# A change to a kernel

A Trainium2 kernel in raw Bass. Each change is traced through the code before it is run; then its result is given, and at the end why.

## The inputs

From the reference program:

~~~python
kernel_name = 'mk_sandwich_d1_jaxref_r4_07a4d1'
_drawn_inputs = setup_inputs
def setup_inputs(seed: int=0):
    np.random.seed(seed)
    _w = jnp.asarray
    def _L0_attn_setup():
        import jax, jax.numpy as jnp
        import numpy as np
        from jax import lax
        BLOCK_LEN = 128
        NEG_INF = -1000000000.0
        key = jax.random.key(seed)
        ks = jax.random.split(key, 8)
        N, L, Dm = (2, 2048, 1024)
        W, H, dh = (256, 16, 64)
        s = lambda fan: 1.0 / np.sqrt(fan)
        return {'inputs': jax.random.normal(ks[0], (N, L, Dm), jnp.float32), 'conv_w': jax.random.normal(ks[1], (3, Dm, 3 * W), jnp.float32) * s(3 * Dm), 'conv_b': jnp.zeros((3 * W,), jnp.float32), 'wq': jax.random.normal(ks[2], (W, H, dh), jnp.float32) * s(W), 'bq': jnp.zeros((H, dh), jnp.float32), 'wk': jax.random.normal(ks[3], (W, H, dh), jnp.float32) * s(W), 'bk': jnp.zeros((H, dh), jnp.float32), 'wv': jax.random.normal(ks[4], (W, H, dh), jnp.float32) * s(W), 'bv': jnp.zeros((H, dh), jnp.float32), 'wo': jax.random.normal(ks[5], (H, dh, W), jnp.float32) * s(H * dh), 'bo': jnp.zeros((W,), jnp.float32), 'proj_w': jax.random.normal(ks[6], (W, Dm), jnp.float32) * s(W), 'proj_b': jnp.zeros((Dm,), jnp.float32)}
    _L0_attn_in = _L0_attn_setup()
    def _L0_ffn_setup():
        import jax, jax.numpy as jnp
        import numpy as np
        LORA_R = 16
        SCALE = 16.0 / np.sqrt(16.0)
        NUM_EXPERTS = 4
        TOP_K = 2
        IN_F = 1024
        OUT_F = 1024
        key = jax.random.key(seed)
        k_x, k_a, k_b, k_r = jax.random.split(key, 4)
        x = jax.random.normal(k_x, (2, 512, IN_F), dtype=jnp.float32)
        A = jax.random.normal(k_a, (NUM_EXPERTS, LORA_R, IN_F), dtype=jnp.float32) * (1.0 / np.sqrt(IN_F))
        B = jax.random.normal(k_b, (NUM_EXPERTS, OUT_F, LORA_R), dtype=jnp.float32) * 0.02
        Wr = jax.random.normal(k_r, (NUM_EXPERTS, IN_F), dtype=jnp.float32) * 0.02
        return {'x': x, 'A': A, 'B': B, 'Wr': Wr}
    _L0_ffn_in = _L0_ffn_setup()
    _d = {'L0_attn_inputs': _L0_attn_in['inputs'], 'L0_attn_conv_w': _L0_attn_in['conv_w'], 'L0_attn_conv_b': _L0_attn_in['conv_b'], 'L0_attn_wq': _L0_attn_in['wq'], 'L0_attn_bq': _L0_attn_in['bq'], 'L0_attn_wk': _L0_attn_in['wk'], 'L0_attn_bk': _L0_attn_in['bk'], 'L0_attn_wv': _L0_attn_in['wv'], 'L0_attn_bv': _L0_attn_in['bv'], 'L0_attn_wo': _L0_attn_in['wo'], 'L0_attn_bo': _L0_attn_in['bo'], 'L0_attn_proj_w': _L0_attn_in['proj_w'], 'L0_attn_proj_b': _L0_attn_in['proj_b'], 'L0_ffn_A': _L0_ffn_in['A'], 'L0_ffn_B': _L0_ffn_in['B'], 'L0_ffn_Wr': _L0_ffn_in['Wr']}
    _x0 = _d['L0_attn_inputs']
    _d['L0_attn_inputs'] = jax.random.normal(jax.random.fold_in(jax.random.key(seed), 1), (4, 512, 1024), dtype=_x0.dtype)
    del _x0
    return _d
def setup_inputs(seed=0):
    import zlib
    import numpy as np
    out = dict(_drawn_inputs(seed))
    spreads = {'L0_attn_conv_b': (0.0, 0.1),
     'L0_attn_bq': (0.0, 0.1),
     'L0_attn_bk': (0.0, 0.1),
     'L0_attn_bv': (0.0, 0.1),
     'L0_attn_bo': (0.0, 0.1),
     'L0_attn_proj_b': (0.0, 0.1)}
    factors = {}
    for name, (base, spread) in spreads.items():
        noise = np.random.default_rng([zlib.crc32(name.encode()), seed]).standard_normal(out[name].shape)
        drawn = base * np.exp(spread * noise) if base else spread * noise
        out[name] = jnp.asarray(drawn.astype(out[name].dtype))
    for name, factor in factors.items():
        out[name] = (out[name] * factor).astype(out[name].dtype)
    return out
~~~

## The kernel

This version passes the check below. Parts that the changes do not touch are left out, as marked.

~~~python
import concourse.bass as bass
from concourse import mybir
from contextlib import ExitStack
F32 = mybir.dt.float32
I32 = mybir.dt.int32
F32R = mybir.dt.float32r
ALU = mybir.AluOpType
ACT = mybir.ActivationFunctionType
AX = mybir.AxisListType
P = 128
NB, L, D = 4, 512, 1024
TB = L // P
KD = D // P
# ... lines 14 to 23 left out
E, R = 4, 16
ER = E * R
# ... lines 26 to 34 left out
HALVES = KD // HALF
SLOTS = FILT * HALVES
ALL = NC * SLOTS
RAW_SLOTS, SPLIT_SLOTS = 4, 7
SUM_LEAD = 1
SUMS = 3
LOW_ON_DVE_FIRST = {1, 2, 5, 8, 11, 12, 15, 19, 20, 21, 23, 25, 29, 35, 36, 37, 40, 42, 46, 47}
LEAD, SLOW_LEAD, KEEP_LEAD = 5, 3, 2
# ... lines 43 to 60 stand in the diff
TURNS = {3: (0, 1), 4: (2, 3), 5: (4, 5), 6: (6,), 7: (7,)}
def slot_order(b, turn):
# ... lines 63 to 67 left out
def side(b):
    if b < 0:
        return {28 + 2 * t: [("load_x", (1, t))] for t in range(TB)}
    plan = {}
# ... lines 72 to 99 left out
CHUNKS = chunk_names()
# ... lines 101 to 111 left out
LOADED = [k for k, name in enumerate(CHUNKS) if not is_summed(name) and not is_whole(k)]
# ... lines 113 to 118 left out
def low_on_dve(k):
# ... lines 120 to 122 left out
    _, b, c, j, half = name
    turn = C_ORDER.index(c)
    return turn * SLOTS + slot_order(b, turn).index((j, half)) in LOW_ON_DVE_FIRST
class Plan:
    def __init__(self):
# ... lines 128 to 130 left out
        self.bank, self.drain = {}, {}
# ... lines 132 to 134 left out
    def put(self, *stage):
        self.stages.append(stage)
        self.known.add(stage)
    def at(self, name):
        return [s[1:] for s in self.stages if s[0] == name]
    def later(self, ticks, step):
        self.pending.append((self.clock + ticks, step))
    def tick(self):
        self.clock += 1
        due = [p for p in self.pending if p[0] <= self.clock]
        self.pending = [p for p in self.pending if p[0] > self.clock]
        for _, step in due:
            step()
# ... lines 148 to 150 left out
    def take(self, use, kind, *freed):
        turns = self.turns[kind]
        n = len(turns)
        turns.append(freed)
        self.bank[use] = kind, n % 2, turns[n - 2] if n >= 2 else None
    def drained(self, use, kind):
        self.drain[use] = self.turns[kind][-2:]
    def load_chunks(self):
# ... lines 159 to 161 left out
        while self.loaded < len(LOADED):
# ... lines 163 to 166 left out
            if n >= RAW_SLOTS and CHUNKS[LOADED[n - RAW_SLOTS]][:2] == ("conv", 0):
                _, _, c, _, half = CHUNKS[LOADED[n - RAW_SLOTS]]
# ... lines 169 to 212 left out
    def conv(self, b, turn, slot):
        c = C_ORDER[turn]
        if slot == 0 and turn == 1:
            self.drained(("conv", b), "stream")
# ... lines 217 to 224 left out
        for kt in range(KW):
# ... lines 226 to 242 left out
    def project_wo(self, b, h):
        if h == 0:
            self.drained(("project_wo", b), "side")
        self.use_chunk("wo", b, h)
        self.put("project_wo", b, h)
    def project_out(self, b, kinds=("side",) * TB):
        for t, kind in enumerate(kinds):
            for n in range(2):
# ... lines 251 to 253 left out
                self.put("project_out", b, t, n)
                self.put("proj_bias", b, t, n)
    def norm2(self, b, t0, n):
        self.std("ln2", b, t0, n)
    def norm3(self, b, t0, n):
        self.std("ln3", b, t0, n)
    def lora_turn(self, b, t):
        for half in range(2):
# ... lines 262 to 270 stand in the diff
    def lora_out(self, b, t0, n, kinds=("side", "turn")):
        for t, kind in zip(range(t0, t0 + n), kinds):
            for j in range(2):
                self.take(("lora_out", b, t, j), kind, "ln4", b, t, j)
        self.put("lora_out", b, t0, n)
        self.std("ln4", b, t0, n)
    def conv_chunks(self, b, a, z):
        plan = side(b - 1)
# ... lines 279 to 283 left out
    def step(self, stage, *args):
        steps = {
            "project_out": self.project_out, "norm2": self.norm2, "norm3": self.norm3, "lora_turn": self.lora_turn,
            "lora_mid": self.lora_mid, "turn_mid": self.turn_mid, "lora_out": self.lora_out,
        }
        if stage in steps:
            steps[stage](*args)
        else:
            self.put(stage, *args)
    def make(self):
        put = self.put
# ... lines 295 to 305 left out
        for kt in range(KD):
# ... lines 307 to 315 left out
            elif kt == 0:
                self.split_chunks(1)
        put("x_hi", 0, KD - 1)
        put("x_lo", 0, KD - 1)
# ... lines 320 to 325 stand in the diff
            done = 0
# ... lines 327 to 341 stand in the diff
                    self.project_wo(b, i - LAG)
                turns, before = TURNS.get(i, ()) if more else (), TURNS.get(i - 1, ()) if more else ()
# ... lines 344 to 386 left out
                if i == 0 and b and more:
                    for t in (TB - 2, TB - 1):
                        put("load_x", b + 1, t)
                if more and i in FILL:
                    self.conv_chunks(b + 1, done, done + FILL[i])
                    done += FILL[i]
            put("finish_wo", b)
# ... lines 394 to 403 stand in the diff
        self.sem, self.count, self.raised = sem, {e: i + 1 for i, e in enumerate(events)}, 0
    def __call__(self, *event):
        return self.sem, self.count[event]
    def __contains__(self, event):
        return event in self.count
    def now(self, *event):
        self.raised += 1
        assert self.count[event] == self.raised, event
        return self.sem, 1
# ... lines 413 to 422 left out
        self.engine, self.seen = engine, {}
    def wait_ge(self, sem, value):
        if self.seen.get(sem.name, 0) < value:
            self.engine.wait_ge(sem, value)
            self.seen[sem.name] = value
def build(nc, x, conv_w, wq, wk, wv, wo, proj_w, biases, proj_b, aw, b_t, out):
    with ExitStack() as ctx:
        def sb(name, shape, dt=F32):
            return ctx.enter_context(nc.sbuf_tensor(name, shape, dt))
        def sem(name):
            return ctx.enter_context(nc.semaphore(name))
        ident = sb("ident", [P, P])
# ... lines 435 to 440 left out
        aw_sb = sb("aw_sb", [P, KD, ER + E])
# ... lines 442 to 461 left out
        o_lo = sb("o_lo", [P, L], F32R)
        po_hi = sb("po_hi", [P, KW, L], F32R)
        po_lo = sb("po_lo", [P, KW, L], F32R)
        work = [sb(f"work{t}", [P, D]) for t in range(TB)]
        y = [v[:, t, :] for t in range(TB)]
        x3_t = prob_t[:, :, :].rearrange("p g (k n) -> p (g k) n", n=P)
# ... lines 468 to 473 left out
        norms = {}
        for name in ("ln1", "ln2", "ln3", "ln4"):
            norms[name] = (sb(name + "_mv", [P, TB, 2]), sb(name + "_r", [P, TB]), sb(name + "_nmr", [P, TB]))
# ... lines 477 to 483 stand in the diff
        rank = sb("rank", [P, TB, E])
        gtop = sb("gtop", [P, TB])
# ... lines 486 to 492 stand in the diff
        conv_banks = [bank[2:4], bank[0:2]]
        banks_of = {"stream": bank[0:2], "v": bank[2:4], "turn": bank[4:6], "side": bank[6:8]}
        kept_pairs = nc.dram_tensor("kept_pairs", (len(KEPT), P, 2, CHUNK), F32, kind="Internal").ap()
        plan = Plan()
        stages, at = plan.stages, plan.at
# ... lines 498 to 512 left out
        tiles = lambda name: [(b, t) for b, t0, n in at(name) for t in range(t0, t0 + n)]
# ... lines 514 to 516 left out
        chunk_used = Signal(sem("chunk_used"), plan.over)
# ... lines 518 to 522 left out
        proj_part = Signal(sem("proj_part"), [s for s in at("project_out") if s[1] < TB - 1])
        x3_turned = Signal(sem("x3_turned"), tiles_by_half("lora_turn"))
# ... lines 525 to 530 stand in the diff
        split_high = Signal(sem("split_high"), at("split"))
        m12_out = Signal(sem("m12_out"), at("conv_out"))
        c_high = Signal(sem("c_high"), at("conv_split"))
        v_out = Signal(sem("v_out"), at("project_v"))
        q_out = Signal(sem("q_out"), [(b, h) for b, h, j in at("project_qk") if j == 0])
# ... lines 536 to 542 stand in the diff
        moe_done = Signal(sem("moe_done"), tiles("out_shift"))
        lora_high = Signal(sem("lora_high"), [(i,) for i in range(2)])
        stats_done = Signal(sem("stats_done"), [
            e for s in stages for e in {
                "x_stats": lambda b, t: [("ln1", b, t)],
                "proj_bias": lambda b, t, n: [("ln2", b, t, n)],
                "x1_stats": lambda b, t0, n: [("ln3", b, t) for t in range(t0, t0 + n)],
                "lora_out": lambda b, t0, n: [("ln4", b, t, j) for t in range(t0, t0 + n) for j in range(2)],
            }.get(s[0], lambda *a: [])(*s[1:])])
        std_steps = Signal(sem("std_steps"), [s + (i,) for s in at("std") for i in range(3 + 3 * NEWTON_STEPS + (s[0] == "ln4"))])
# ... lines 553 to 566 left out
        rtotal_done = Signal(sem("rtotal_done"), at("normalise"))
        prob_t_full = Signal(sem("prob_t_full"), heads("turn_prob"))
# ... lines 569 to 574 stand in the diff
        shifted = Signal(sem("shifted"), at("gates"))
        mid2_full = Signal(sem("mid2_full"), at("gates"))
        ln4_added = Signal(sem("ln4_added"), [(b, t, j) for b, t in tiles("out_scale") for j in range(2)])
# ... lines 578 to 583 stand in the diff
        split_low_pool = Signal(sem("split_low_pool"), [(k,) for (k,) in at("split") if not low_on_dve(k)])
        m12_summed = Signal(sem("m12_summed"), [s + (i,) for s in at("conv_out") for i in range(2)])
# ... lines 586 to 589 left out
        s_tap1 = [[sem(f"s_tap1_{i}_{h}") for h in range(HALVES)] for i in range(2)]
        s_small, s_lora = sem("s_small"), sem("s_lora")
# ... lines 592 to 595 left out
        for stage, *a in stages:
# ... lines 597 to 606 left out
            elif stage == "load_x":
                work_full.expect(s_work[a[1]], "x", *a)
            elif stage == "load_residual":
                work_full.expect(s_work[a[1]], "residual", *a)
            elif stage == "store":
                for t in (a[1], a[1] + 1):
                    stored.expect(s_out[t], a[0], t)
        x_scaled = lambda b, t: x_scaled_act(b, t) if t < TB // 2 else x_scaled_dve(b, t)
# ... lines 615 to 620 stand in the diff
        proj_done = lambda b, t, n: proj_part(b, t, n) if t < TB - 1 else chunk_used(NUMBER["proj", b, n, KW - 1])
        c_turn = lambda c: C_ORDER.index(c)
        norm_done = lambda norm, b, t: next(std_done(*s[:3]) for s in at("std") if s[:2] == (norm, b) and s[2] <= t < s[2] + s[3])
        mid_ready = lambda b, t: next(mid_t_full(*s) for s in at("turn_mid") if s[0] == b and s[1] <= t < s[1] + s[2])
# ... lines 625 to 631 stand in the diff
            def take(use):
                kind, i, freed = plan.bank[use]
                if freed:
                    w.wait_ge(*bank_free(*freed))
                return banks_of[kind][i]
            def drained(use):
                for freed in plan.drain[use]:
# ... lines 639 to 651 left out
            def turn_x(b, kt):
                w.wait_ge(*ident_steps("full"))
                dst = take(("turn_x", b, kt))
# ... lines 655 to 658 left out
            def set_up():
                w.wait_ge(s_small, 3 * 16)
            def conv(b, turn, slot):
# ... lines 662 to 671 left out
                acc = (outer_bank[:, 0:L2], inner_bank[:, 0:L2], m2_bank[:, L2:L], m3_bank[:, L2:L])[j]
# ... lines 673 to 680 left out
            def project_v(b, n, t):
                if n == 0 and t == 0:
                    w.wait_ge(*conv_added(b, NC - 2))
                acc = take(("project_v", b, n, t))
# ... lines 685 to 694 left out
            def project_qk(b, h, j):
# ... lines 696 to 698 left out
                acc = take(("project_qk", b, h, j))
# ... lines 700 to 721 left out
            def turn_prob(b, h):
                for g in range(2):
                    dst = take(("turn_prob", b, h, g))
# ... lines 725 to 728 left out
            def attend(b, h):
                acc = take(("attend", b, h))
# ... lines 731 to 747 left out
            def project_out(b, t, n):
                acc = take(("project_out", b, t, n))
                toks = slice(t * P, (t + 1) * P)
                for kt in range(KW):
                    k, wh, wl = use_chunk("proj", b, n, kt)
                    w.wait_ge(*po_low_done(b, kt))
                    ins = mm3(acc[:, :], po_hi[:, kt, toks], po_lo[:, kt, toks], wh[:, :], wl[:, :], kt == 0, kt == KW - 1)
                    if t == TB - 1:
                        ins.then_inc(*chunk_used.now(k))
# ... lines 757 to 775 stand in the diff
                for i in range(n):
                    ins = pe.transpose(dst[:, i * P:(i + 1) * P], mid2[:, t0 + i, :].bitcast(F32), ident[:, :])
                ins.then_inc(*mid_turned.now(b, t0, n))
            def lora_out(b, t0, n):
                w.wait_ge(*mid_ready(b, t0))
                w.wait_ge(*lora_low(1))
                for t in range(t0, t0 + n):
                    for j in range(2):
                        acc = take(("lora_out", b, t, j))
                        cols = slice(j * 512, (j + 1) * 512)
                        pe.matmul(acc[:, :], mid_t[:, t, :], lora_b[0][:, cols], start=True, stop=False)
                        pe.matmul(acc[:, :], mid_t[:, t, :], lora_b[1][:, cols], start=False, stop=True).then_inc(*delta.now(b, t, j))
# ... lines 788 to 794 stand in the diff
                    run[stage](*args)
        def scalar_program(act):
            w = Waits(act)
            def scale_row(norm, b, t, dst, src):
                _, rr, nmr = norms[norm]
                w.wait_ge(*norm_done(norm, b, t))
                return act.activation(dst, src, ACT.Identity, bias=nmr[:, t:t + 1], scale=rr[:, t:t + 1])
            def scale_x(b, t):
                if t < TB // 2:
                    scale_row("ln1", b, t, work[t][:, :], work[t][:, :]).then_inc(*x_scaled_act.now(b, t))
            def small_on_act():
                w.wait_ge(s_small, 3 * 16)
            def copy_x(b, kt):
                w.wait_ge(*x_turned(b, kt))
                if b or kt >= 2:
                    w.wait_ge(*filt_pool(*back(KD, b, kt, 2)))
                    w.wait_ge(*filt_dve(*back(KD, b, kt, 2)))
                dst = banks_of["turn"][plan.bank["turn_x", b, kt][1]]
                act.activation(xt[kt % 2][:, 1:L + 1], dst[:, :], ACT.Copy).then_inc(*xt_full.now(b, kt))
# ... lines 814 to 846 left out
            def conv_split(b, turn):
# ... lines 848 to 850 left out
                elif b:
                    w.wait_ge(*v_full(b - 1, 1, TB - 1))
                w.wait_ge(*conv_added(b, turn))
                act.activation(c_hi[:, c, :], conv_out, ACT.Copy).then_inc(*c_high.now(b, turn))
            def project_v(b, n, t):
# ... lines 856 to 862 stand in the diff
                    kind, i, _ = plan.bank["project_qk", b, h, j]
                    w.wait_ge(*qk_done(b, h, 0))
                    if h:
                        w.wait_ge(*scored(b, h - 1, 1))
                    act.activation(q_t[:, :], banks_of[kind][i][:, :], ACT.Identity, bias=head_bias(0, h)).then_inc(*q_out.now(b, h))
# ... lines 868 to 874 left out
            def attend(b, h):
                kind, i, _ = plan.bank["attend", b, h]
# ... lines 877 to 879 left out
                act.activation(o_hi[:, :], banks_of[kind][i][:, :], ACT.Identity, bias=head_bias(2, h)).then_inc(*o_high.now(b, h))
            def finish_wo(b):
# ... lines 882 to 890 stand in the diff
                    w.wait_ge(*x3_turned(b, t, half))
                    if t:
                        w.wait_ge(*mid_done(b, t - 1))
                    act.activation(x3_t[:, half * 4:(half + 1) * 4, :], banks_of[kind][i][:, :].rearrange("p (k n) -> p k n", n=P),
                                   ACT.Copy).then_inc(*x3_t_full.now(b, t, half))
            def gates(b, t0, n):
# ... lines 897 to 899 left out
            def turn_mid(b, t0, n):
                kind, i, _ = plan.bank["turn_mid", b, t0]
                w.wait_ge(*mid_turned(b, t0, n))
                act.activation(mid_t[:, t0:t0 + n, :], banks_of[kind][i][:, 0:n * P].rearrange("p (t n) -> p t n", n=P),
                               ACT.Copy).then_inc(*mid_t_full.now(b, t0, n))
            def out_shift(b, t0, n):
                _, _, nmr = norms["ln4"]
                for t in range(t0, t0 + n):
                    w.wait_ge(*ln4_added(b, t, 1))
                    act.activation(work[t][:, :], work[t][:, :], ACT.Identity, bias=nmr[:, t:t + 1]).then_inc(*moe_done.now(b, t))
            def store(b, t0, n):
                for t in range(t0, t0 + n):
                    w.wait_ge(*moe_done(b, t))
                    act.dma_start(out[b * TB + t], work[t][:, :]).then_inc(s_out[t], 16)
# ... lines 914 to 917 left out
                act.dma_start(kept_pairs[KEPT_AT[weights_of(CHUNKS[k])], :, :, 0:n], w_pair[i][:, :, 0:n].bitcast(F32)).then_inc(s_kept[i], 16)
            run = {
# ... lines 920 to 926 stand in the diff
                    run[stage](*args)
        def vector_program(dve):
            w = Waits(dve)
            def std(norm, b, t0, n):
                mv, rr, nmr = norms[norm]
                ts = slice(t0, t0 + n)
                r, h, u = rr[:, ts], varh[:, ts], newton[:, ts]
                step = [0]
# ... lines 935 to 961 left out
            def x_stats(b, t):
                w.wait_ge(*work_full("x", b, t))
                both_halves(t, work[t]).then_inc(*stats_done.now("ln1", b, t))
            def scale_x(b, t):
                if t >= TB // 2:
                    _, rr, nmr = norms["ln1"]
                    w.wait_ge(*norm_done("ln1", b, t))
                    dve.tensor_scalar(work[t][:, :], work[t][:, :], rr[:, t:t + 1], nmr[:, t:t + 1],
                                      ALU.mult, ALU.add).then_inc(*x_scaled_dve.now(b, t))
            def filter_x(b, kt):
# ... lines 972 to 975 left out
                if b and (b > 1 or kt):
                    w.wait_ge(*f_low(*back(KD, b, kt, 1)))
                elif b or kt >= 2:
                    w.wait_ge(*f_low(*back(KD, b, kt, 2)))
# ... lines 980 to 985 left out
            def sum_(k):
                _, b, c, j, half = CHUNKS[k]
                cols = slice(half * CHUNK, (half + 1) * CHUNK)
                src = raw_of(k)
                if j == 3:
# ... lines 991 to 996 left out
                    dve.tensor_tensor(outer[:, cols], raw_of(first)[:, :], src[:, :], ALU.add).then_inc(*outer_full.now(c, half))
                elif j in (1, 2):
# ... lines 999 to 1004 left out
                    dve.tensor_tensor(src, outer[:, cols], tap1[c_turn(c) % 2][:, cols],
                                      ALU.add if j == 1 else ALU.subtract).then_inc(*sum_full.now(k))
# ... lines 1007 to 1017 left out
            def set_up():
                w.wait_ge(s_small, 3 * 16)
                w.wait_ge(*mask_steps("full"))
                w.wait_ge(*before_steps(E - 1))
            def conv_add(b, turn):
# ... lines 1023 to 1028 left out
                w.wait_ge(s_small, 3 * 16)
                w.wait_ge(*m12_summed(b, turn, 0))
                dve.scalar_tensor_tensor(out=conv_out[:, 0:L:2], in0=outer_bank[:, 0:L2], scalar=conv_bias(c),
                                         in1=m12_sums[:, 0, :], op0=ALU.add, op1=ALU.add).then_inc(*even_out.now(b, turn))
                w.wait_ge(*m12_summed(b, turn, 1))
                dve.scalar_tensor_tensor(out=conv_out[:, 1:L:2], in0=m12_sums[:, 1, :], scalar=conv_bias(c),
                                         in1=m3_bank[:, L2:L], op0=ALU.add, op1=ALU.subtract).then_inc(*conv_added.now(b, turn))
# ... lines 1036 to 1039 left out
            def project_qk(b, h, j):
                if j:
                    kind, i, _ = plan.bank["project_qk", b, h, j]
# ... lines 1043 to 1045 left out
                    dve.tensor_scalar(k_t[:, :], banks_of[kind][i][:, :], head_bias(1, h), None, ALU.add).then_inc(*k_out.now(b, h))
            def scores(b, h):
                for g in range(2):
# ... lines 1049 to 1056 left out
                    dve.tensor_scalar(ntop[:, g, :], top[:, g, :], -QK_SCALE, None, ALU.mult).then_inc(*ntop_done.now(b, h, g))
# ... lines 1058 to 1060 left out
            def turn_prob(b, h):
                for g in range(2):
                    kind, i, _ = plan.bank["turn_prob", b, h, g]
# ... lines 1064 to 1066 left out
                    dve.tensor_copy(prob_t[:, g, :], banks_of[kind][i][:, :]).then_inc(*prob_t_full.now(b, h, g))
            def attend(b, h):
                kind, i, _ = plan.bank["attend", b, h]
                w.wait_ge(*o_high(b, h))
                dve.scalar_tensor_tensor(out=o_lo[:, :], in0=banks_of[kind][i][:, :], scalar=head_bias(2, h), in1=o_hi[:, :].bitcast(F32),
                                         op0=ALU.add, op1=ALU.subtract).then_inc(*o_low_done.now(b, h))
            def finish_wo(b):
                for m in range(KW):
                    w.wait_ge(*po_high(b, m))
                    dve.scalar_tensor_tensor(out=po_lo[:, m, :], in0=wo_banks[m][:, :], scalar=out_bias(m), in1=po_hi[:, m, :].bitcast(F32),
                                             op0=ALU.add, op1=ALU.subtract).then_inc(*po_low_done.now(b, m))
            def proj_bias(b, t, n):
                kind, i, _ = plan.bank["project_out", b, t, n]
# ... lines 1080 to 1082 left out
                dve.tensor_tensor(half, banks_of[kind][i][:, :], projb[:, n * 512:(n + 1) * 512], ALU.add).then_inc(*attn_out.now(b, t, n))
                w.wait_ge(*attn_out(b, t, n))
                dve.bn_stats(stats[:, t, n, :], half).then_inc(*stats_done.now("ln2", b, t, n))
            def add_norm2(b, t0, n):
                _, rr, _ = norms["ln2"]
                w.wait_ge(*norm_done("ln2", b, t0))
                for t in range(t0, t0 + n):
                    w.wait_ge(*work_full("residual", b, t))
                    dve.scalar_tensor_tensor(out=work[t][:, :], in0=y[t], scalar=rr[:, t:t + 1], in1=work[t][:, :],
                                             op0=ALU.mult, op1=ALU.add).then_inc(*x1_done.now(b, t))
            def x1_stats(b, t0, n):
# ... lines 1094 to 1107 stand in the diff
                own = logits[:, ts, :].rearrange("p t (i o) -> p t i o", o=1).broadcast_to(wide)
                other = logits[:, ts, :].rearrange("p t (o j) -> p t o j", o=1).broadcast_to(wide)
                spread = lambda a, m: a[:, ts].rearrange("p (t o) -> p t o", o=1).broadcast_to([P, n, m])
                step = [0]
                def link(ins):
                    event = (b, t0, n, step[0])
                    ins.then_inc(*gate_steps.now(*event))
                    w.wait_ge(*gate_steps(*event))
                    step[0] += 1
                for t in range(t0, t0 + n):
                    w.wait_ge(*logits_out(b, t))
                link(dve.tensor_reduce(gtop[:, ts], logits[:, ts, :], AX.X, ALU.max))
                dve.tensor_tensor(gexp[:, ts, :], logits[:, ts, :], spread(gtop, E), ALU.subtract).then_inc(*shifted.now(b, t0, n))
# ... lines 1121 to 1138 left out
            def lora_out(b, t0, n):
                for t in range(t0, t0 + n):
                    for j in range(2):
                        kind, i, _ = plan.bank["lora_out", b, t, j]
                        w.wait_ge(*delta(b, t, j))
                        dve.bn_stats(stats[:, t, j, :], banks_of[kind][i][:, :]).then_inc(*stats_done.now("ln4", b, t, j))
            def out_scale(b, t0, n):
                _, rr, _ = norms["ln4"]
                w.wait_ge(*norm_done("ln4", b, t0))
                for t in range(t0, t0 + n):
                    for j in range(2):
                        kind, i, _ = plan.bank["lora_out", b, t, j]
                        half = work[t][:, j * 512:(j + 1) * 512]
                        dve.scalar_tensor_tensor(out=half, in0=banks_of[kind][i][:, :], scalar=rr[:, t:t + 1], in1=half,
                                                 op0=ALU.mult, op1=ALU.add).then_inc(*ln4_added.now(b, t, j))
            run = {
                "std": std, "x_stats": x_stats, "scale_x": scale_x, "filter_x": filter_x, "x_lo": x_lo, "sum": sum_, "split": split,
# ... lines 1156 to 1162 stand in the diff
                    run[stage](*args)
        def gpsimd_program(pool):
            w = Waits(pool)
            def constants():
                pool.memset(ident[:, :], 0.0).then_inc(*ident_steps.now("zero"))
                pool.memset(mask[:, :], 0.0).then_inc(*mask_steps.now("zero"))
                w.wait_ge(*ident_steps("zero"))
                pool.affine_select(out=ident[:, :], in_=ident[:, :], compare_op=ALU.not_equal, fill=1.0,
                                   base=0, pattern=[[-1, P]], channel_multiplier=1).then_inc(*ident_steps.now("full"))
# ... lines 1172 to 1177 stand in the diff
                pool.memset(before[:, :, :, :], 0.0).then_inc(*before_steps.now(0))
                w.wait_ge(*before_steps(0))
                for i in range(1, E):
                    pool.memset(before[:, :, i, 0:i], 1.0).then_inc(*before_steps.now(i))
            def filter_x(b, kt):
# ... lines 1183 to 1186 left out
                if b and (b > 1 or kt):
                    w.wait_ge(*f_low(*back(KD, b, kt, 1)))
                elif b or kt >= 2:
                    w.wait_ge(*f_low(*back(KD, b, kt, 2)))
                pool.tensor_tensor(buf[:, 0, :], d[0], d[2], ALU.subtract)
                pool.tensor_tensor(buf[:, 1, :], d[1], d[2], ALU.add).then_inc(*filt_pool.now(b, kt))
# ... lines 1193 to 1204 left out
            def normalise(b, h, g):
                w.wait_ge(*rtotal_done(b, h, g))
                pool.tensor_tensor(prob[:, g, :, :], prob[:, g, :, :],
                                   rtotal[:, g, :].rearrange("p (t o) -> p t o", o=1).broadcast_to([P, TB, P]),
                                   ALU.mult).then_inc(*prob_full.now(b, h, g))
# ... lines 1210 to 1215 left out
        def sync_program(sp):
# ... lines 1217 to 1229 left out
            def load(k):
# ... lines 1231 to 1233 left out
                if n >= RAW_SLOTS:
# ... lines 1235 to 1237 left out
                    if CHUNKS[earlier][:2] == ("conv", 0):
                        _, _, c, j, half = CHUNKS[earlier]
                        w.wait_ge(*outer_full(c, half))
                by_tile = slot[:, :].rearrange("p (k n) -> p k n", k=HALF)
                if name[0] == "conv":
                    _, b, c, j, half = name
# ... lines 1244 to 1247 left out
                elif name[0] == "v":
                    _, b, half, kt = name
                    sp.dma_start(slot[:, :], wv[kt * P:(kt + 1) * P, half * 512:(half + 1) * 512]).then_inc(full, 16)
                elif name[0] == "proj":
                    _, b, half, kt = name
# ... lines 1253 to 1265 left out
            def load_x(b, t):
# ... lines 1267 to 1325 left out
~~~

## The check

Each version is built for the chip and then run in the instruction-level simulator with its race detector on. The run must end, and the outputs must be finite and agree with the reference within bounds. A version can fail by a data race, a semaphore race, a deadlock, NaN or inf, wrong values, a read of memory that it has not written, or a refusal by the build. The simulator fills memory that was never written with NaN and refuses most reads of bytes that still belong to an earlier tile.

## Change 1, to the kernel above

~~~diff
--- before.py
+++ after.py
@@ -43,18 +43,19 @@
 LAG = 3
 SIDE = [
     (9, "project_out", ("side", "turn") * 2), (10, "norm2", 0, TB), (12, "add_norm2", 0, 1), (13, "add_norm2", 1, 1),
-    (14, "add_norm2", 2, 1), (15, "add_norm2", 3, 1), (16, "x1_stats", 0, 1), (17, "x1_stats", 1, 1), (18, "x1_stats", 2, 1),
-    (19, "x1_stats", 3, 1), (20, "norm3", 0, TB), (23, "scale3", 0, 2), (24, "scale3", 2, 2),
-    (26, "lora_turn", 0), (28, "lora_mid", 0), (28, "lora_turn", 1), (30, "lora_mid", 1), (30, "lora_turn", 2),
-    (32, "lora_mid", 2), (32, "lora_turn", 3), (34, "lora_mid", 3), (35, "gates", 0, TB), (38, "turn_mid", 0, TB),
-    (39, "lora_out", 0, 2), (43, "out_scale", 0, 2), (44, "lora_out", 2, 2), (44, "out_shift", 0, 2), (45, "store", 0, 2),
+    (14, "add_norm2", 2, 1), (15, "add_norm2", 3, 1), (16, "x1_stats", 0, 1), (16, "lora_turn", 0), (17, "x1_stats", 1, 1),
+    (18, "x1_stats", 2, 1), (18, "lora_mid", 0), (18, "lora_turn", 1), (19, "x1_stats", 3, 1), (20, "norm3", 0, TB),
+    (20, "lora_mid", 1), (20, "lora_turn", 2), (22, "mid_out", 0), (22, "mid_out", 1), (22, "lora_mid", 2), (22, "lora_turn", 3),
+    (24, "lora_mid", 3), (25, "mid_out", 2), (25, "mid_out", 3), (26, "gates", 0, TB), (29, "turn_mid", 0, TB),
+    (30, "lora_out", 0, 2), (34, "out_scale", 0, 2), (35, "lora_out", 2, 2), (35, "out_shift", 0, 2), (36, "store", 0, 2),
+    (39, "out_scale", 2, 2), (40, "out_shift", 2, 2), (41, "store", 2, 2),
 ]
 TAIL = [
-    ("project_out", ("side", "side", "stream", "stream")), ("norm2", 0, 2), ("add_norm2", 0, 2), ("x1_stats", 0, 2), ("norm3", 0, 2),
-    ("norm2", 2, 2), ("scale3", 0, 2), ("add_norm2", 2, 2), ("lora_turn", 0), ("lora_mid", 0), ("tick",), ("x1_stats", 2, 2),
-    ("norm3", 2, 2), ("lora_turn", 1), ("lora_mid", 1), ("tick",), ("scale3", 2, 2), ("gates", 0, 2), ("lora_turn", 2),
-    ("lora_mid", 2), ("tick",), ("lora_turn", 3), ("lora_mid", 3), ("tick",), ("turn_mid", 0, 2), ("gates", 2, 2),
-    ("lora_out", 0, 2, ("side", "v")), ("turn_mid", 2, 2), ("lora_out", 2, 2, ("stream", "turn")),
+    ("project_out", ("side", "side", "stream", "stream")), ("norm2", 0, TB), ("add_norm2", 0, 1), ("lora_turn", 0),
+    ("add_norm2", 1, 1), ("lora_mid", 0), ("lora_turn", 1), ("x1_stats", 0, 1), ("add_norm2", 2, 1), ("lora_mid", 1), ("lora_turn", 2),
+    ("x1_stats", 1, 1), ("add_norm2", 3, 1), ("lora_mid", 2), ("lora_turn", 3), ("x1_stats", 2, 1), ("x1_stats", 3, 1),
+    ("lora_mid", 3), ("norm3", 0, TB), ("mid_out", 0), ("mid_out", 1), ("mid_out", 2), ("mid_out", 3), ("gates", 0, TB),
+    ("turn_mid", 0, TB), ("lora_out", 0, 4, ("v", "v", "stream", "stream")),
     ("out_scale", 0, 2), ("out_shift", 0, 2), ("store", 0, 2), ("out_scale", 2, 2), ("out_shift", 2, 2), ("store", 2, 2),
 ]
 FILL = {HP: 2, HP + 1: 3, HP + 2: 3}
@@ -262,9 +263,9 @@
             self.take(("lora_turn", b, t, half), "turn", "x3_t", b, t, half)
         self.put("lora_turn", b, t)
     def lora_mid(self, b, t):
-        self.take(("lora_mid", b, t), "side", "logits", b, t)
+        if t % 2 == 0:
+            self.take(("lora_mid", b, t), "side", "logits", b, t + 1)
         self.put("lora_mid", b, t)
-        self.later(1, lambda: self.put("mid_out", b, t))
     def turn_mid(self, b, t0, n):
         self.take(("turn_mid", b, t0), "turn", "mid_t", b, t0, n)
         self.put("turn_mid", b, t0, n)
@@ -320,6 +321,8 @@
         done = HALF - 1
         put("lora_weights")
         put("set_up")
+        self.take(("aw_sum",), "turn", "aw_sum")
+        put("aw_sum")
         for b in range(NB):
             more = b + 1 < NB
             self.conv_chunks(b, done, ALL)
@@ -327,15 +330,9 @@
             for t in range(TB):
                 self.tick()
                 self.project_v(b, 0, t)
-                if b and t == 0:
-                    put("out_scale", b - 1, 2, 2)
-                    if more:
-                        put("load_x", b + 1, 0)
-                        put("load_x", b + 1, 1)
-                elif b and t == 1:
-                    put("out_shift", b - 1, 2, 2)
-                elif b and t == 2:
-                    put("store", b - 1, 2, 2)
+                if b and t == 0 and more:
+                    put("load_x", b + 1, 0)
+                    put("load_x", b + 1, 1)
             self.settle()
             for i in range(HP + LAG):
                 if i >= LAG:
@@ -394,10 +391,7 @@
             for t in range(TB):
                 put("load_residual", b, t)
         for stage, *args in TAIL:
-            if stage == "tick":
-                self.tick()
-            else:
-                self.step(stage, NB - 1, *args)
+            self.step(stage, NB - 1, *args)
         self.settle()
 class Signal:
     def __init__(self, sem, events):
@@ -477,7 +471,6 @@
         stats = sb("stats", [P, TB, 2, nc.vector.BN_STATS_DIM])
         varh = sb("varh", [P, TB])
         newton = sb("newton", [P, TB])
-        logits = sb("logits", [P, TB, E])
         above = sb("above", [P, TB, E, E])
         tied = sb("tied", [P, TB, E, E])
         before = sb("before", [P, TB, E, E])
@@ -486,7 +479,10 @@
         gexp = sb("gexp", [P, TB, E])
         gate = sb("gate", [P, TB, E])
         gsum = sb("gsum", [P, TB])
-        mid = sb("mid", [P, TB, ER])
+        lora_in = sb("lora_in", [P, TB, ER + E])
+        mid, logits = lora_in[:, :, 0:ER], lora_in[:, :, ER:ER + E]
+        aw_sum = sb("aw_sum", [P, ER + E])
+        aw_shift = sb("aw_shift", [P, TB, ER + E])
         mid2, mid_t = (tile[:, :].rearrange("p (t n) -> p t n", t=TB) for tile in (o_lo, o_hi))
         bank = [ctx.enter_context(nc.psum_tensor(f"bank{i}", [P, 512], F32)) for i in range(8)]
         score_banks, wo_banks = bank[2:4], bank[6:8]
@@ -525,6 +521,7 @@
         mid_done = Signal(sem("mid_done"), at("lora_mid"))
         mid_turned = Signal(sem("mid_turned"), at("turn_mid"))
         delta = Signal(sem("delta"), [(b, t, j) for b, t in tiles("lora_out") for j in range(2)])
+        aw_sum_done = Signal(sem("aw_sum_done"), at("aw_sum"))
         x_scaled_act = Signal(sem("x_scaled_act"), [s for s in at("scale_x") if s[1] < TB // 2])
         xt_full = Signal(sem("xt_full"), at("copy_x"))
         f_high = Signal(sem("f_high"), at("x_hi"))
@@ -536,7 +533,6 @@
         exp_done = Signal(sem("exp_done"), [s[:3] for s in at("exp") if s[3] == 1])
         o_high = Signal(sem("o_high"), at("attend"))
         po_high = Signal(sem("po_high"), [(b, m) for (b,) in at("finish_wo") for m in range(KW)])
-        ln3_done = Signal(sem("ln3_done"), tiles("scale3"))
         x3_t_full = Signal(sem("x3_t_full"), tiles_by_half("lora_turn"))
         gexp_done = Signal(sem("gexp_done"), at("gates"))
         mid_t_full = Signal(sem("mid_t_full"), at("turn_mid"))
@@ -569,6 +565,8 @@
         o_low_done = Signal(sem("o_low_done"), at("attend"))
         po_low_done = Signal(sem("po_low_done"), [(b, m) for (b,) in at("finish_wo") for m in range(KW)])
         attn_out = Signal(sem("attn_out"), at("proj_bias"))
+        aw_summed = Signal(sem("aw_summed"), at("aw_sum"))
+        shift_ready = Signal(sem("shift_ready"), at("mid_out"))
         x1_done = Signal(sem("x1_done"), tiles("add_norm2"))
         logits_out = Signal(sem("logits_out"), at("mid_out"))
         gate_steps = Signal(sem("gate_steps"), [s + (i,) for s in at("gates") for i in range(11)])
@@ -578,6 +576,7 @@
         lora_low = Signal(sem("lora_low"), [(i,) for i in range(2)])
         ident_steps = Signal(sem("ident_steps"), [("zero",), ("full",)])
         mask_steps = Signal(sem("mask_steps"), [("zero",), ("full",)])
+        ones_done = Signal(sem("ones_done"), at("constants"))
         pad_done = Signal(sem("pad_done"), [(i, col) for i in range(2) for col in (0, L + 1)])
         before_steps = Signal(sem("before_steps"), [(i,) for i in range(E)])
         filt_pool = Signal(sem("filt_pool"), at("filter_x"))
@@ -615,6 +614,8 @@
         split_low = lambda k: split_low_dve(k) if low_on_dve(k) else split_low_pool(k)
         raw_ready = lambda k: sum_full(k) if k in SUMMED else raw_full(k)
         conv_done = lambda b, turn: chunk_used(NUMBER["conv", b, C_ORDER[turn], J_ORDER[-1], HALVES - 1])
+        mid_place = lambda b, t: (*plan.bank["lora_mid", b, t - t % 2][:2], t % 2 * 256)
+        ones = o_lo[:, 0:P].bitcast(F32)
         v_full = lambda b, n, t: v_part(b, n, t) if t < TB - 1 else chunk_used(NUMBER["v", b, n, KW - 1])
         qk_done = lambda b, h, j: chunk_used(NUMBER["qk", b, h]) if j else q_part(b, h)
         wo_done = lambda b, h: chunk_used(NUMBER["wo", b, h])
@@ -625,7 +626,7 @@
         def bank_free(kind, *event):
             return {
                 "xt": xt_full, "v_out": v_out, "q_out": q_out, "k_out": k_out, "prob_t": prob_t_full, "o_low": o_low_done,
-                "attn_out": attn_out, "x3_t": x3_t_full, "logits": logits_out, "mid_t": mid_t_full, "ln4": ln4_added,
+                "attn_out": attn_out, "x3_t": x3_t_full, "logits": logits_out, "mid_t": mid_t_full, "ln4": ln4_added, "aw_sum": aw_summed,
             }[kind](*event)
         def tensor_program(pe):
             w = Waits(pe)
@@ -757,19 +758,29 @@
                 if t < TB - 1:
                     ins.then_inc(*proj_part.now(b, t, n))
             def lora_turn(b, t):
-                w.wait_ge(*ln3_done(b, t))
+                w.wait_ge(*x1_done(b, t))
                 for half in range(2):
                     dst = take(("lora_turn", b, t, half))
                     for i in range(4):
                         kt = half * 4 + i
-                        ins = pe.transpose(dst[:, i * P:(i + 1) * P], y[t][:, kt * P:(kt + 1) * P], ident[:, :])
+                        ins = pe.transpose(dst[:, i * P:(i + 1) * P], work[t][:, kt * P:(kt + 1) * P], ident[:, :])
                     ins.then_inc(*x3_turned.now(b, t, half))
             def lora_mid(b, t):
-                acc = take(("lora_mid", b, t))
+                if t % 2 == 0:
+                    take(("lora_mid", b, t))
+                kind, i, col = mid_place(b, t)
+                acc = banks_of[kind][i][:, col:col + ER + E]
                 for kt in range(KD):
                     w.wait_ge(*x3_t_full(b, t, kt // 4))
-                    ins = pe.matmul(acc[:, 0:ER + E], x3_t[:, kt, :], aw_sb[:, kt, :], start=kt == 0, stop=kt == KD - 1)
+                    ins = pe.matmul(acc, x3_t[:, kt, :], aw_sb[:, kt, :], start=kt == 0, stop=kt == KD - 1)
                 ins.then_inc(*mid_done.now(b, t))
+            def sum_aw():
+                acc = take(("aw_sum",))
+                w.wait_ge(s_small, 3 * 16)
+                w.wait_ge(*ones_done())
+                for kt in range(KD):
+                    ins = pe.matmul(acc[:, 0:ER + E], ones, aw_sb[:, kt, :], start=kt == 0, stop=kt == KD - 1)
+                ins.then_inc(*aw_sum_done.now())
             def turn_mid(b, t0, n):
                 dst = take(("turn_mid", b, t0))
                 w.wait_ge(*mid2_full(b, t0, n))
@@ -788,7 +799,7 @@
             run = {
                 "turn_x": turn_x, "set_up": set_up, "conv": conv, "project_v": project_v, "project_qk": project_qk, "scores": scores,
                 "turn_prob": turn_prob, "attend": attend, "project_wo": project_wo, "project_out": project_out,
-                "lora_turn": lora_turn, "lora_mid": lora_mid, "turn_mid": turn_mid, "lora_out": lora_out,
+                "lora_turn": lora_turn, "lora_mid": lora_mid, "turn_mid": turn_mid, "lora_out": lora_out, "aw_sum": sum_aw,
             }
             for stage, *args in stages:
                 if stage in run:
@@ -856,7 +867,7 @@
                 kind, i, _ = plan.bank["project_v", b, n, t]
                 w.wait_ge(*v_full(b, n, t))
                 if b:
-                    w.wait_ge(*x3_turned(b - 1, t, 1))
+                    w.wait_ge(*x1_done(b - 1, t))
                 act.activation(v[:, t, n * 512:(n + 1) * 512], banks_of[kind][i][:, :], ACT.Copy).then_inc(*v_out.now(b, n, t))
             def project_qk(b, h, j):
                 if j == 0:
@@ -882,9 +893,6 @@
                 for m in range(KW):
                     w.wait_ge(*wo_done(b, HP - 1))
                     act.activation(po_hi[:, m, :], wo_banks[m][:, :], ACT.Identity, bias=out_bias(m)).then_inc(*po_high.now(b, m))
-            def scale3(b, t0, n):
-                for t in range(t0, t0 + n):
-                    scale_row("ln3", b, t, y[t], work[t][:, :]).then_inc(*ln3_done.now(b, t))
             def lora_turn(b, t):
                 for half in range(2):
                     kind, i, _ = plan.bank["lora_turn", b, t, half]
@@ -920,7 +928,7 @@
                 "scale_x": scale_x, "small_on_act": small_on_act, "copy_x": copy_x, "x_hi": x_hi, "split": split,
                 "lora_weights": lora_weights, "conv_out": conv_out_, "conv_split": conv_split, "project_v": project_v,
                 "project_qk": project_qk, "exp": exp, "attend": attend, "finish_wo": finish_wo, "keep": keep, "store": store,
-                "scale3": scale3, "lora_turn": lora_turn, "gates": gates, "turn_mid": turn_mid, "out_shift": out_shift,
+                "lora_turn": lora_turn, "gates": gates, "turn_mid": turn_mid, "out_shift": out_shift,
             }
             for stage, *args in stages:
                 if stage in run:
@@ -1094,14 +1102,22 @@
                 for t in range(t0, t0 + n):
                     w.wait_ge(*x1_done(b, t))
                     both_halves(t, work[t]).then_inc(*stats_done.now("ln3", b, t))
+            def sum_aw():
+                kind, i, _ = plan.bank["aw_sum",]
+                w.wait_ge(*aw_sum_done())
+                dve.tensor_copy(aw_sum[:, :], banks_of[kind][i][:, 0:ER + E]).then_inc(*aw_summed.now())
             def mid_out(b, t):
-                kind, n, _ = plan.bank["lora_mid", b, t]
-                acc = banks_of[kind][n]
-                w.wait_ge(*mid_done(b, t))
+                kind, i, col = mid_place(b, t)
+                _, rr, nmr = norms["ln3"]
+                w.wait_ge(*norm_done("ln3", b, t))
+                w.wait_ge(*aw_summed())
                 if b:
                     w.wait_ge(*mid2_full(b - 1, 0, TB))
-                dve.tensor_copy(mid[:, t, :], acc[:, 0:ER])
-                dve.tensor_copy(logits[:, t, :], acc[:, ER:ER + E]).then_inc(*logits_out.now(b, t))
+                dve.tensor_scalar(aw_shift[:, t, :], aw_sum[:, :], nmr[:, t:t + 1], None, ALU.mult).then_inc(*shift_ready.now(b, t))
+                w.wait_ge(*mid_done(b, t))
+                w.wait_ge(*shift_ready(b, t))
+                dve.scalar_tensor_tensor(out=lora_in[:, t, :], in0=banks_of[kind][i][:, col:col + ER + E], scalar=rr[:, t:t + 1],
+                                         in1=aw_shift[:, t, :], op0=ALU.mult, op1=ALU.add).then_inc(*logits_out.now(b, t))
             def gates(b, t0, n):
                 ts = slice(t0, t0 + n)
                 wide = [P, n, E, E]
@@ -1156,7 +1172,7 @@
                 "lora_weights": lora_weights, "set_up": set_up, "conv_add": conv_add, "conv_split": conv_split,
                 "project_qk": project_qk, "scores": scores, "normalise": normalise, "turn_prob": turn_prob, "attend": attend,
                 "finish_wo": finish_wo, "proj_bias": proj_bias, "add_norm2": add_norm2, "x1_stats": x1_stats, "mid_out": mid_out,
-                "gates": gates, "lora_out": lora_out, "out_scale": out_scale,
+                "gates": gates, "lora_out": lora_out, "out_scale": out_scale, "aw_sum": sum_aw,
             }
             for stage, *args in stages:
                 if stage in run:
@@ -1172,6 +1188,7 @@
                 w.wait_ge(*mask_steps("zero"))
                 pool.affine_select(out=mask[:, :], in_=mask[:, :], compare_op=ALU.is_ge, fill=NEG_INF,
                                    base=0, pattern=[[-1, P]], channel_multiplier=1).then_inc(*mask_steps.now("full"))
+                pool.memset(ones, 1.0).then_inc(*ones_done.now())
                 for i in range(2):
                     for col in (0, L + 1):
                         pool.memset(xt[i][:, col:col + 1], 0.0).then_inc(*pad_done.now(i, col))
~~~

### Trace

1. The diff, hunk by hunk.
- SIDE and TAIL: `scale3` goes; `lora_turn` and `lora_mid` move ahead of `norm3`; `mid_out` becomes an explicit stage; the last `out_scale`/`out_shift`/`store` move into SIDE (39 to 41); the tail `lora_out` takes four tiles on "v","v","stream","stream".
- Plan `lora_mid`: one "side" bank per two tiles, freed by `logits` of t+1.
- `make`: takes a "turn" bank for `aw_sum`; the stores after `project_v` go; the tail tick goes.
- Buffers: `lora_in` [P,4,68] with views `mid`, `logits`; `aw_sum`, `aw_shift`.
- Signals: `aw_sum_done`, `aw_summed`, `shift_ready`, `ones_done`; `ln3_done` goes.
- `ones` is a view of `o_lo`; `mid_place` gives column 0 or 256.
- PE: transposes read `work[t]`; `sum_aw` added. ACT: `project_v` waits `x1_done`. DVE: `sum_aw`, new `mid_out`. Pool: memset of `ones`.

2. The algebra. ln3 gives x3 = rr*x1 + nmr per token. x3 @ aw = rr*(x1 @ aw) + nmr*colsum(aw). `sum_aw` multiplies a ones matrix [128,128] by `aw_sb[:, kt, :]` for kt 0..7, so each output partition holds the column sum over 1024 rows. `aw_shift = aw_sum*nmr`, then `acc*rr + aw_shift`. The identity holds. `nmr` is the shift, as `scale_row` uses `bias=nmr`, `scale=rr`.

3. Does anything still read normalised x3 in `y[t]`? The old `scale3` wrote `y[t]` from `work[t]`; its only printed reader was `lora_turn`. `out_scale` adds into `work[t]`, which is x1 in both versions. The residual remains x1.

4. PSUM pairing. Tile t=0 writes columns 0..67, t=1 writes 256..323 of the same bank. Each group begins with `start=kt == 0`. The Trainium skill's PSUM page says `first_mm` clears bits, not data, over the whole bank. Group t=0 is finished (kt=7) before group t=1 starts, since both are in order on PE, so t=0's data stands.

5. Bank conflict within the pair: does DVE read tile 0's columns while PE writes tile 1's? DVE `mid_out(b,0)` waits `norm_done("ln3", b, 0)` and `mid_done(b,0)`. `std_done` for norm3 over TB requires x1_stats of all tiles, which wait `x1_done`, not PE matmuls. In SIDE, `mid_out 0` is at step 22 after `lora_mid 1` at 20. DVE's wait is only `mid_done(b,0)`; nothing printed waits for `mid_done(b,1)`. `norm3` on DVE depends on x1 alone. So on DVE, mid_out(b,0) could run while PE is still performing lora_mid(b,1) in the same bank.
Is there an indirect order? PE lora_mid(b,1) waits `x3_t_full(b,1,1)` on ACT; ACT waits `x3_turned(b,1)`, which needs PE. DVE, between step 20 and 22, handles scores, turn_prob, attend, and `conv_add` of the attention pipeline. DVE's `scores(b+?,h)` waits for PE score matmuls issued in stage order; PE is in order, and the skill says matmuls start and complete in program order. If a DVE stage between `lora_mid 1` (20) and `mid_out 0` (22) waits on a later PE matmul, then lora_mid 1 is complete.

6. That indirect order in SIDE. Steps go to 41 and the loop over i to HP + LAG; its slots issue project_qk, scores or attend, as the `make` loop suggests. DVE `project_qk` with j=1 waits `qk_done(b,h,1)`, a PE event, and scores wait for PE. Between slot 20 and slot 22 there is at least slot 21's work, in which DVE needs PE output of slot 21, which PE issues after slot 20's `lora_mid 1`. Slots with i below HP have such work if the conv/attention of the batch runs then; the side indices may be offset against conv slots too, and conv_add, filter work and so on also consume PE results. Steps 22 for `mid_out 0`, `mid_out 1` precede `lora_mid 2`; 24 `lora_mid 3`, 25 `mid_out 2`. For pair (2,3): `lora_mid 3` at 24, `mid_out 2` at 25. Between them stands one slot's boundary; the order of work inside a slot is in left-out lines, so whether a PE-dependent DVE wait lies between is not shown.

7. TAIL, where no attention work intervenes. Order: ..., lora_mid 2, lora_turn 3, x1_stats 2, x1_stats 3, lora_mid 3, norm3, mid_out 0.. DVE: add_norm2, x1_stats, std ln3, mid_out 0, 1, 2, 3. PE lora_mid 3 must be complete or ordered before mid_out 2 reads the same bank. DVE `mid_out(3,2)` waits `mid_done(b,2)`, and before that mid_out(3,1) waits `mid_done(b,1)`. Nothing there waits `mid_done(b,3)`. PE after lora_mid 2: lora_turn 3 transposes finished earlier than lora_mid 2 (take order: lora_mid 2 then lora_turn 3), then lora_mid 3 after ACT's copy. ACT's `lora_turn(b,3)` waits `mid_done(b,2)`, then copies both halves; PE then runs eight fp32 matmuls. DVE after mid_done(b,2) runs mid_out 2 at once if norm3 is done. The timing may separate them, as norm3's Newton chain is long, but no semaphore does.

8. Is that a fault for the check? The bytes are disjoint: columns 0..67 read, 256..323 written. The skill raises `PSUM_COLLISION` for a PE write against a VectorE read of one bank × quadrant, even at disjoint columns, and asks for guarding by bank × quadrant. Both instructions cover all four quadrants. Wait lines of mid_out close it only for the same tile. The remaining question is whether the detector flags by ordering or by overlap in time; the check counts a PSUM bank conflict among unordered accesses.
The existing kernel seems to tend bank sharing elsewhere: conv's `inner_bank[:, 0:L2]` and `m2_bank[:, L2:L]`, read after `conv_done`, a whole-turn signal. `finish_wo` on DVE waits `po_high(b,m)`, so ACT and DVE take turns on one bank. That shows a bank-level discipline.

9. `ones` in `o_lo`. Pool memsets `o_lo[:,0:P]` at setup; PE reads it in `sum_aw`, after `ones_done`. DVE's first attend writes `o_lo` after PE attend matmuls, which follow `sum_aw` on PE in order and complete in order. Closed by `w.wait_ge(*o_high(b, h))`, which descends from PE. Values 1.0 are exact.

10. `aw_sum` bank: take ("turn") waits for the earlier user; freed by `aw_summed`, present in `bank_free`. `s_small` wait of 3*16 covers aw_sb as `set_up` uses it.

11. `lora_in` reuse: mid_out waits `mid2_full(b-1,0,TB)`, so `mid` is free; `logits` were read by earlier DVE instructions of the same gates, which that wait covers too. `v` reuse: y[t]'s last reader is add_norm2, so `x1_done(b-1,t)` closes it.

12. Tail `lora_out` banks "v","v","stream","stream" for t 0..3: j=0,1 take two banks each, so eight takes over four banks, each kind used by two tiles. Tile 1 on "v" must wait for tile 0's `ln4_added`, which is out_scale, issued after `std("ln4", b, 0, 4)`. That std needs `stats_done("ln4")` of all four tiles, including tile 1's `delta`. PE's lora_out for tile 1 waits `ln4_added(b,0,0)`: `turns[n-2]` for tile 1 j=0 is tile 0 j=0, freed by `("ln4", b, 0, 0)`. DVE lora_out(b,0,4) waits `delta(b,1,0)` before std and out_scale. PE waits on DVE, DVE waits on PE: a cycle. `kinds` pairs by `zip(range(t0, t0+n), kinds)`: t=0 "v", t=1 "v". banks_of["v"] has two banks, so j=0 and j=1 use both. The cycle is certain.

13. The weighing. The tail cycle hangs on every schedule: PE in `take(("lora_out", 3, 1, 0))` needs `ln4_added(3,0,0)`, which DVE raises only in `out_scale`, after the bn_stats that needs `delta(3,1,0)`. The pair-bank race of steps 5 to 8 comes earlier but depends on timing and on the detector's rule. An unseen redefinition of `banks_of` is excluded: `"v": bank[2:4]` is printed. The forecast is a hang, with the bank conflict as the alternative first failure.

Verdict before the run: it deadlocks (chance of passing: 4 in 100).

### Result

The version failed with a data race.

~~~text
PsumBankConflict: PSUM bank conflict (core 0): DVE READ(bank6) and the earlier PE WRITE(bank6) both use PSUM bank 6, partitions 0-31, and nothing orders them: the earlier instruction is PE instruction #1364 and engine DVE is only synchronized with PE instructions through #1324.
Prior Instruction I-1742 :  PE Matmult out=[dt.float32@bank6_set+256:[[512, 128], [1, 68]]] in=[dt.float32@aw_sb_set+476:[[544, 128], [1, 68]], dt.float32@prob_t_set+896:[[1024, 128], [1, 128]]] start_tensor_calc=False stop_tensor_calc=True tile_size=(128, 128) tile_position=(0, 0)  update:S[mid_done]++1
Current Instruction I-7913 : DVE TensorScalarPtr wait:S[shift_ready]>=1 out=[dt.float32@lora_in_set:[[272, 128], [1, 68]]] in=[dt.float32@bank6_set:[[512, 128], [1, 68]], dt.float32@ln3_r_set:[[4, 128], [1, 1]], dt.float32@aw_shift_set:[[272, 128], [1, 68]]] op0=AluOpType.mult reverse0=False op1=AluOpType.add reverse1=False apply_transpose=False is_tensor_scalar_addr=False is_scalar_tensor_tensor=True is_tensor_tensor_scan=False negate_second_output=False  update:S[logits_out]++1
~~~

## Trying a fix

Step 5 found it: the PE write at bank6+256 is `lora_mid(0, 1)`, kt 7 (aw_sb 476 = 7*68); the DVE read is `mid_out(0, 0)`, waiting only `mid_done(b, t)`. The wait must count the pair's second tile. Step 12's tail cycle, still unreached, needs four bank kinds.

~~~diff
--- before.py
+++ after.py
@@ -56,5 +56,5 @@
     ("x1_stats", 1, 1), ("add_norm2", 3, 1), ("lora_mid", 2), ("lora_turn", 3), ("x1_stats", 2, 1), ("x1_stats", 3, 1),
     ("lora_mid", 3), ("norm3", 0, TB), ("mid_out", 0), ("mid_out", 1), ("mid_out", 2), ("mid_out", 3), ("gates", 0, TB),
-    ("turn_mid", 0, TB), ("lora_out", 0, 4, ("v", "v", "stream", "stream")),
+    ("turn_mid", 0, TB), ("lora_out", 0, 4, ("side", "v", "stream", "turn")),
     ("out_scale", 0, 2), ("out_shift", 0, 2), ("store", 0, 2), ("out_scale", 2, 2), ("out_shift", 2, 2), ("store", 2, 2),
 ]
@@ -1115,5 +1115,5 @@
                     w.wait_ge(*mid2_full(b - 1, 0, TB))
                 dve.tensor_scalar(aw_shift[:, t, :], aw_sum[:, :], nmr[:, t:t + 1], None, ALU.mult).then_inc(*shift_ready.now(b, t))
-                w.wait_ge(*mid_done(b, t))
+                w.wait_ge(*mid_done(b, t - t % 2 + 1))
                 w.wait_ge(*shift_ready(b, t))
                 dve.scalar_tensor_tensor(out=lora_in[:, t, :], in0=banks_of[kind][i][:, col:col + ER + E], scalar=rr[:, t:t + 1],
~~~

Both tiles' matmuls now precede either read, and both lists place `lora_mid` 1 and 3 before the pair's `mid_out`, so no cycle arises. The tail's eight outputs get eight banks; their frees are `logits`, `x3_t`, `mid_t`, `attn_out` and earlier `v` events, none of them `ln4` of the same stage. What remains is a hidden ordering fault in the moved stages, for instance around `ones` or in left-out takes of "turn". Chance of passing: 77 in 100.

The patched version passed the check.

The pass confirms that the two hunks together suffice, though not on a chip, where the patched version was not run. It cures the bank conflict: both reads now follow the pair's last matmul, which gives up reading the even tile during the odd tile's matmuls. The try's "waiting only `mid_done(b, t)`" is too narrow: `mid_out` also waits for `norm_done`, `aw_summed` and `shift_ready`. The bank-kind hunk was not tested alone.

## Why change 1 failed

The deciding rule, in the message and the Trainium skill's PSUM page alike, goes by bank and partition quadrant, so disjoint columns do not help. Before the change each tile took its own "side" bank, so `mid_done(b, t)` covered its only writer.

The second fault is a cycle: a bank taken again within one `lora_out` stage is freed by `ln4_added`, which DVE raises only after that whole stage. Before the change no bank was taken twice within a stage.

The conflict can show on a chip too: the skill reports `PSUM_COLLISION` and wrong read data when a TensorE write and a VectorE read overlap in one bank and quadrant. Whether these two would overlap in time was not run.

The trace in hindsight. Step 5 found the missing wait; step 6 then let the failing pair go: "Between slot 20 and slot 22 there is at least slot 21's work, in which DVE needs PE output". It took SIDE's numbers for attention heads, and so did step 5 where it puts `scores`, `turn_prob` and `attend` between 20 and 22. `conv_chunks` opens with `plan = side(b - 1)`, so they count conv slots, and both DVE's `conv_add` and the signal for conv output, `conv_done`, go by turn, not by slot.

Step 8 took the detector to go by order, which the printed check does not state but the message bears out: "nothing orders them". Step 13 still made the conflict depend on timing and so ranked wrongly: the unordered pair in batch 0 precedes the tail of batch 3.

Step 12's cycle follows from the printed lines, but that hang was not run: the first run stopped before the tail, and the patched version gives each tile its own kind.

Step 7 also says that `lora_turn` 3 finished before `lora_mid` 2, although it follows it on PE.

Two smaller slips remain. Step 5 says that nothing printed waits for `mid_done(b,1)`, but ACT's `lora_turn(b, 2)` and DVE's own `mid_out(b, 1)` do; neither orders the read in `mid_out(b, 0)`. Step 1 says that `lora_turn` and `lora_mid` move ahead of `norm3`, which holds for all tiles in TAIL, but in SIDE only for `lora_turn` 0 and 1 and `lora_mid` 0.

To carry over. When a change packs a second accumulation into a PSUM bank, check that every read of the bank is ordered, before or after, against every matmul that writes the same bank and partition quadrant, not only against those that wrote its own columns. Here the read waits for the pair's last matmul; making the second tile's matmuls wait for the read would satisfy the rule too. When an indirect order is claimed through work in between, identify which loop the schedule's slot numbers count.
